# Layernorm, then causal attention plus gated channel mix, with residual

A Trainium2 kernel in raw Bass, and a series of changes to it. Each change is traced through the code, then its result is given.

The kernel runs 16 batches as a software pipeline of 16 slots per batch, one attention head per slot: `run` unrolls a prologue from slot -10 to 5, loops over turns, and unrolls a tail. In each slot Tensor forms the masked-block scores, at most one SIDE entry (a projection, the transpose of the normalised input, or a channel-mix product) into one of two ps_side banks, and the transposes and, in alternate slots, value products or an output projection of heads two to five slots back. Scalar evacuates projections and takes the exponentials, Vector masks, normalises and copies, Pool does small subtractions and products, and Sync moves x and y. All order between engines comes from semaphores, most of whose targets `Slot.count` derives from turn and slot, and a ps_side bank is reused only after the `side_read` semaphore of the entry that `last_in_bank()` finds.

## The reference

~~~python
import numpy as np
import jax
import jax.numpy as jnp
def _softmax(x, axis=-1):
    return jax.nn.softmax(x, axis=axis)
def _gelu(x):
    return jax.nn.gelu(x, approximate=True)
def _silu(x):
    return jax.nn.silu(x)
def _sigmoid(x):
    return jax.nn.sigmoid(x)
def _layernorm(x, axis=-1, eps=1e-05):
    m = jnp.mean(x, axis=axis, keepdims=True)
    v = jnp.var(x, axis=axis, keepdims=True)
    return (x - m) / jnp.sqrt(v + eps)
def _scatter_add(tgt, idx, src, axis=0):
    return tgt.at[idx].add(src)
def _segment_sum(src, seg, n):
    return jax.ops.segment_sum(src, seg, n)
kernel_name = 'mk_prb_d1_jaxref_r8_e2b032'
def setup_inputs(seed: int=0):
    np.random.seed(seed)
    _w = jnp.asarray
    def _L0_attn_setup():
        import jax, jax.numpy as jnp
        import numpy as np
        B, S, E, H, D = (4, 256, 128, 16, 64)
        def _large_negative_number(dtype):
            return jnp.asarray(-0.7 * jnp.finfo(dtype).max, dtype=dtype)
        key = jax.random.key(seed)
        k1, k2, k3 = jax.random.split(key, 3)
        x = jax.random.normal(k1, (B, S, E), dtype=jnp.float32)
        qkv_w = jax.random.normal(k2, (E, H, 3 * D), dtype=jnp.float32) * (1.0 / np.sqrt(E))
        qkv_b = jnp.zeros((H, 3 * D), dtype=jnp.float32)
        out_w = jax.random.normal(k3, (H, D, E), dtype=jnp.float32) * (1.0 / np.sqrt(H * D))
        out_b = jnp.zeros((E,), dtype=jnp.float32)
        return {'x': x, 'qkv_w': qkv_w, 'qkv_b': qkv_b, 'out_w': out_w, 'out_b': out_b}
    _L0_attn_in = _L0_attn_setup()
    def _L0_ffn_setup():
        import jax, jax.numpy as jnp
        import numpy as np
        DIM = 128
        def _reference_tuple_inner(x, W_r, W_k, W_v, mu_r, mu_k):
            B, T, C = x.shape
            x_prev = jnp.concatenate([jnp.zeros((B, 1, C), x.dtype), x[:, :-1, :]], axis=1)
            xr = mu_r * x + (1.0 - mu_r) * x_prev
            xk = mu_k * x + (1.0 - mu_k) * x_prev
            r = jax.nn.sigmoid(jnp.einsum('btc,dc->btd', xr, W_r))
            k = jnp.einsum('btc,dc->btd', xk, W_k)
            k_act = jnp.square(jax.nn.relu(k))
            out = r * jnp.einsum('btc,dc->btd', k_act, W_v)
            new_state = x[:, -1, :]
            return (out, new_state)
        key = jax.random.key(seed)
        ks = jax.random.split(key, 6)
        B, T, C = (8, 256, DIM)
        x = jax.random.normal(ks[0], (B, T, C), dtype=jnp.float32)
        s = 1.0 / np.sqrt(C)
        W_r = jax.random.uniform(ks[1], (C, C), jnp.float32, -s, s)
        W_k = jax.random.uniform(ks[2], (C, C), jnp.float32, -s, s)
        W_v = jax.random.uniform(ks[3], (C, C), jnp.float32, -s, s)
        mu_r = jax.random.uniform(ks[4], (C,), jnp.float32)
        mu_k = jax.random.uniform(ks[5], (C,), jnp.float32)
        return {'x': x, 'W_r': W_r, 'W_k': W_k, 'W_v': W_v, 'mu_r': mu_r, 'mu_k': mu_k}
    _L0_ffn_in = _L0_ffn_setup()
    _d = {'L0_attn_x': _L0_attn_in['x'], 'L0_attn_qkv_w': _L0_attn_in['qkv_w'], 'L0_attn_qkv_b': _L0_attn_in['qkv_b'], 'L0_attn_out_w': _L0_attn_in['out_w'], 'L0_attn_out_b': _L0_attn_in['out_b'], 'L0_ffn_W_r': _L0_ffn_in['W_r'], 'L0_ffn_W_k': _L0_ffn_in['W_k'], 'L0_ffn_W_v': _L0_ffn_in['W_v'], 'L0_ffn_mu_r': _L0_ffn_in['mu_r'], 'L0_ffn_mu_k': _L0_ffn_in['mu_k']}
    _x0 = _d['L0_attn_x']
    _d['L0_attn_x'] = jax.random.normal(jax.random.fold_in(jax.random.key(seed), 1), (16, 256, 128), dtype=_x0.dtype)
    del _x0
    return _d
def reference(L0_attn_x, L0_attn_qkv_w, L0_attn_qkv_b, L0_attn_out_w, L0_attn_out_b, L0_ffn_W_r, L0_ffn_W_k, L0_ffn_W_v, L0_ffn_mu_r, L0_ffn_mu_k):
    def _L0_attn_ref(x, qkv_w, qkv_b, out_w, out_b):
        import jax, jax.numpy as jnp
        import numpy as np
        B, S, E, H, D = (4, 256, 128, 16, 64)
        def _large_negative_number(dtype):
            return jnp.asarray(-0.7 * jnp.finfo(dtype).max, dtype=dtype)
        qkv = jnp.einsum('bse,ehd->bshd', x, qkv_w) + qkv_b
        q, k, v = jnp.split(qkv, 3, axis=-1)
        logits = jnp.einsum('bqhd,bkhd->bhqk', q, k)
        logits = logits / jnp.sqrt(jnp.asarray(q.shape[-1], logits.dtype))
        mask = jnp.tril(jnp.ones((q.shape[1], q.shape[1]), dtype=jnp.bool_))
        logits = jnp.where(mask, logits, _large_negative_number(logits.dtype))
        probs = jax.nn.softmax(logits, axis=-1)
        attn = jnp.einsum('bhqk,bkhd->bqhd', probs, v)
        return jnp.einsum('bqhd,hde->bqe', attn, out_w) + out_b
    def _L0_ffn_ref(x, W_r, W_k, W_v, mu_r, mu_k):
        import jax, jax.numpy as jnp
        import numpy as np
        DIM = 128
        def _reference_tuple_inner(x, W_r, W_k, W_v, mu_r, mu_k):
            B, T, C = x.shape
            x_prev = jnp.concatenate([jnp.zeros((B, 1, C), x.dtype), x[:, :-1, :]], axis=1)
            xr = mu_r * x + (1.0 - mu_r) * x_prev
            xk = mu_k * x + (1.0 - mu_k) * x_prev
            r = jax.nn.sigmoid(jnp.einsum('btc,dc->btd', xr, W_r))
            k = jnp.einsum('btc,dc->btd', xk, W_k)
            k_act = jnp.square(jax.nn.relu(k))
            out = r * jnp.einsum('btc,dc->btd', k_act, W_v)
            new_state = x[:, -1, :]
            return (out, new_state)
        return _reference_tuple_inner(x, W_r, W_k, W_v, mu_r, mu_k)[0]
    x = L0_attn_x
    xn = _layernorm(x, axis=-1)
    x = x + _L0_attn_ref(xn, L0_attn_qkv_w, L0_attn_qkv_b, L0_attn_out_w, L0_attn_out_b) + _L0_ffn_ref(xn, L0_ffn_W_r, L0_ffn_W_k, L0_ffn_W_v, L0_ffn_mu_r, L0_ffn_mu_k)
    return x
_drawn_inputs = setup_inputs
def setup_inputs(seed=0):
    import zlib
    import numpy as np
    out = dict(_drawn_inputs(seed))
    spreads = {'L0_attn_qkv_b': (0.0, 0.1), 'L0_attn_out_b': (0.0, 0.1)}
    factors = {'L0_ffn_W_r': 3.264, 'L0_ffn_mu_r': 6.42}
    for name, (base, spread) in spreads.items():
        noise = np.random.default_rng([zlib.crc32(name.encode()), seed]).standard_normal(out[name].shape)
        drawn = base * np.exp(spread * noise) if base else spread * noise
        out[name] = jnp.asarray(drawn.astype(out[name].dtype))
    for name, factor in factors.items():
        out[name] = (out[name] * factor).astype(out[name].dtype)
    return out
~~~

## The kernel

This version passes the check below.

~~~python
from contextlib import ExitStack
import concourse.bass as bass
from concourse import mybir
ALU = mybir.AluOpType
ACT = mybir.ActivationFunctionType
F32 = mybir.dt.float32
F32R = mybir.dt.float32r
P = 128
BATCHES, TOKENS, E = 16, 256, 128
HEADS, D = 16, 64
PAIRS = HEADS // 2
QB = TOKENS // P
SPLIT = P + TOKENS
CAUSAL = P + TOKENS
HALF = HEADS * D // 2
EPS = 1e-5
MASKED = -0.7 * 3.4028234663852886e38
HIGHEST = 3.4e38
SLOTS = HEADS
TURN = 6
TURN_LAG, PV_LAG, OUT_LAG = 2, 3, 4
SIDE = {0: ("v", 0, 1), 1: ("qk", 4), 2: ("mix_rk",), 3: ("qk", 5), 4: ("v", 1, 0), 5: ("qk", 6),
        6: ("mix_v",), 7: ("qk", 7), 8: ("v", 1, 1), 9: ("xT",), 11: ("qk", 0), 12: ("qk", 1),
        13: ("v", 0, 0), 14: ("qk", 2), 15: ("qk", 3)}
KINDS = {s[0] for s in SIDE.values()}
FIRST = 9
START = 6 - SLOTS
HALVES = (slice(0, D), slice(D, P))
CHUNKS = (slice(0, 4), slice(4, 8), slice(8, 16))
HI_AT = (-10, -9, -6)
LO_AT = (-9, -7, -4)
def chunk_of(head):
    return next(n for n, heads in enumerate(CHUNKS) if head < heads.stop)
class Slot:
    def __init__(self, turn, c):
        self.turn, self.c = turn, c
        self.t = c % SLOTS
    def back(self, n):
        return Slot(self.turn, self.c - n)
    def number(self):
        return self.turn * SLOTS + self.c if isinstance(self.turn, int) else None
    def batch(self, ahead=0):
        n = self.number()
        return n is None or 0 <= n // SLOTS + ahead < BATCHES
    def side_exists(self):
        return self.t in SIDE and self.batch(self.t >= FIRST)
    def count(self, per_window, so_far):
        return self.turn * per_window + (self.c // SLOTS) * per_window + so_far
    def heads(self):
        return self.count(SLOTS, self.t + 1)
    def pairs(self):
        return self.count(PAIRS, self.t // 2 + 1)
    def side(self, kind):
        slots = [s for s, what in SIDE.items() if what[0] == kind]
        return self.count(len(slots), sum(s >= FIRST for s in slots) + sum(s <= self.t for s in slots))
    def last_in_bank(self):
        return next(s for s in (self.back(n) for n in range(2, SLOTS, 2)) if s.t in SIDE)
def build(nc, x, xT, qkv_w, qkv_b, out_w, out_b, w_r, w_k, w_v, mu_r, mu_k, outT):
    with ExitStack() as ctx:
        def sb(name, shape, dt=F32):
            return ctx.enter_context(nc.sbuf_tensor(name, shape, dt))
        def bank(name):
            return ctx.enter_context(nc.psum_tensor(name, [P, 512], F32))
        def sem(name):
            return ctx.enter_context(nc.semaphore(name))
        wqkv = sb("wqkv", [E, HEADS, 3 * D])
        wq = [sb("wq_hi", [E, HEADS, D], F32R), sb("wq_lo", [E, HEADS, D], F32R)]
        wk = [sb("wk_hi", [E, HEADS, D], F32R), sb("wk_lo", [E, HEADS, D], F32R)]
        wv = [sb("wv_hi", [E, HEADS, D], F32R), sb("wv_lo", [E, HEADS, D], F32R)]
        bias = sb("bias", [P, 3, PAIRS])
        wo = sb("wo", [P, PAIRS, E])
        bo = sb("bo", [E, 1])
        wr_sb, wk_sb, wv_sb = sb("mix_wr", [E, E]), sb("mix_wk", [E, E]), sb("mix_wv", [E, E])
        mu = sb("mu", [E, 2])
        ident = sb("ident", [P, P])
        mask = sb("mask", [P, CAUSAL])
        rsqrt_exp = sb("rsqrt_exp", [P, QB])
        eps = sb("eps", [P, QB])
        clear = sb("clear", [P, 5])
        x_in = sb("x_in", [P, QB, E])
        stats = sb("stats", [P, QB, 6])
        mean_var = sb("mean_var", [P, QB, 2])
        var_eps = sb("var_eps", [P, QB])
        rstd = sb("rstd", [P, QB])
        xn = sb("xn", [P, QB, E])
        xnT = sb("xnT", [E, 1 + TOKENS])
        xnT_hi, xnT_lo = sb("xnT_hi", [E, TOKENS], F32R), sb("xnT_lo", [E, TOKENS], F32R)
        qk = sb("qk", [P, PAIRS, 2 * TOKENS])
        stack = sb("stack", [P, HEADS, SPLIT], F32R)
        q_lo = sb("q_lo", [P, PAIRS, P], F32R)
        v = sb("v", [P, QB, HEADS * D])
        x_res = sb("x_res", [E, TOKENS])
        x_step = sb("x_step", [E, TOKENS])
        x_mix = sb("x_mix", [E, 2, TOKENS])
        r_tanh = sb("r_tanh", [E, TOKENS])
        k_relu = sb("k_relu", [E, TOKENS])
        k_act = sb("k_act", [E, TOKENS])
        gated = sb("gated", [E, TOKENS])
        rest = sb("rest", [E, TOKENS])
        y = sb("y", [E, TOKENS])
        scores = sb("scores", [P, 2, CAUSAL])
        neg_top = sb("neg_top", [P, 4, QB])
        probs = sb("probs", [P, 4, CAUSAL])
        total = sb("total", [P, 4, QB])
        inv_total = sb("inv_total", [P, 4, QB])
        probsT = sb("probsT", [P, 4, CAUSAL])
        attnT = sb("attnT", [P, 2, TOKENS])
        ps_scores = [bank("ps_scores0"), bank("ps_scores1")]
        ps_turn = [bank("ps_turn0"), bank("ps_turn1")]
        ps_attn = bank("ps_attn")
        ps_out = bank("ps_out")
        ps_side = [bank("ps_side0"), bank("ps_side1")]
        qkv_w_in = [sem(f"qkv_w_in{n}") for n in range(len(CHUNKS))]
        small_in = sem("small_in")
        weights_in = sem("weights_in")
        x_in_loaded = sem("x_in_loaded")
        x_res_loaded = sem("x_res_loaded")
        y_free = sem("y_free")
        mask_parts = sem("mask_parts")
        consts_ready = sem("consts_ready")
        hi_ready = sem("hi_ready")
        weights_split = sem("weights_split")
        stats_done = sem("stats_done")
        mean_done = sem("mean_done")
        var_done = sem("var_done")
        rstd_done = sem("rstd_done")
        xn_done = sem("xn_done")
        xnT_done = sem("xnT_done")
        xnT_hi_done = sem("xnT_hi_done")
        xnT_split = sem("xnT_split")
        side_done = {k: sem(f"side_{k}_done") for k in sorted(KINDS)}
        qk_ready = sem("qk_ready")
        qk_hi_ready = sem("qk_hi_ready")
        q_lo_even, q_lo_odd = sem("q_lo_even"), sem("q_lo_odd")
        k_lo_even = sem("k_lo_even")
        qk_lo_ready = sem("qk_lo_ready")
        v_ready = sem("v_ready")
        step_done = sem("step_done")
        mix_done = sem("mix_done")
        relu_done = sem("relu_done")
        k_act_done = sem("k_act_done")
        gated_done = sem("gated_done")
        residue_done = sem("residue_done")
        scores_done = sem("scores_done")
        masked_done = sem("masked_done")
        exp_done = sem("exp_done")
        inv_done = sem("inv_done")
        norm_done = sem("norm_done")
        turned = sem("turned")
        probsT_even = sem("probsT_even")
        probsT_odd = sem("probsT_odd")
        pv_done = sem("pv_done")
        attnT_done = sem("attnT_done")
        out_done = sem("out_done")
        y_done = sem("y_done")
        side_read = {"xT": xnT_done, "qk": qk_ready, "v": v_ready, "mix_rk": relu_done, "mix_v": gated_done}
        block = ctx.enter_context(nc.Block())
        SMALL_LOADS, WEIGHT_LOADS, CONSTS = 4, 4, 5
        BLOCK_COLS = [slice(0, P), slice(P, CAUSAL)]
        def wait(eng, signal, n):
            if not isinstance(n, int) or n > 0:
                eng.wait_ge(signal, n)
        def run(eng, slot_work, last=SLOTS + OUT_LAG):
            for c in range(START, TURN):
                slot_work(Slot(0, c))
            with eng.Fori(0, BATCHES - 1) as turn:
                for c in range(TURN, TURN + SLOTS):
                    slot_work(Slot(turn, c))
            for c in range(TURN, last + 1):
                slot_work(Slot(BATCHES - 1, c))
        def rows(first):
            return x[first, :].rearrange("(b p) e -> p b e", p=P)
        @block.sync
        def _(sync):
            sync.dma_start(x_in[:], rows(slice(0, TOKENS))).then_inc(x_in_loaded, 16)
            for n, heads in enumerate(CHUNKS):
                sync.dma_start(wqkv[:, heads, :], qkv_w[:, heads, :]).then_inc(qkv_w_in[n], 16)
            sync.dma_start(wr_sb[:], w_r).then_inc(weights_in, 16)
            sync.dma_start(wk_sb[:], w_k).then_inc(weights_in, 16)
            sync.dma_start(wv_sb[:], w_v).then_inc(weights_in, 16)
            sync.dma_start(wo[:], out_w.rearrange("(c p) e -> p c e", p=P)).then_inc(weights_in, 16)
            sync.dma_start(x_res[:], xT[:, 0:TOKENS]).then_inc(x_res_loaded, 16)
            sync.wait_ge(xn_done, 1)
            sync.dma_start(x_in[:], rows(slice(TOKENS, 2 * TOKENS))).then_inc(x_in_loaded, 16)
            def load_x(done, tokens):
                sync.wait_ge(xn_done, done)
                sync.dma_start(x_in[:], rows(tokens)).then_inc(x_in_loaded, 16)
            def load_residual(done, tokens):
                sync.wait_ge(residue_done, done)
                sync.dma_start(x_res[:], xT[:, tokens]).then_inc(x_res_loaded, 16)
            def store(done, tokens):
                sync.wait_ge(y_done, done)
                sync.dma_start(outT[:, tokens], y[:]).then_inc(y_free, 16)
            with sync.Fori(2, BATCHES) as b:
                load_x(b, bass.ds(b * TOKENS, TOKENS))
                load_residual(b - 1, bass.ds(b * TOKENS - TOKENS, TOKENS))
                store(b - 1, bass.ds(b * TOKENS - 2 * TOKENS, TOKENS))
            end = BATCHES * TOKENS
            load_residual(BATCHES - 1, slice(end - TOKENS, end))
            store(BATCHES - 1, slice(end - 2 * TOKENS, end - TOKENS))
            store(BATCHES, slice(end - TOKENS, end))
            sync.wait_ge(y_free, 16 * (BATCHES + 1))
        @block.gpsimd
        def _(pool):
            pool.memset(ident[:], 0.0).then_inc(mask_parts, 1)
            pool.memset(mask[:], 0.0).then_inc(mask_parts, 1)
            pool.memset(xnT[:, 0:1], 0.0).then_inc(mask_parts, 1)
            pool.memset(y[:], 0.0).then_inc(y_free, 16)
            pool.memset(rsqrt_exp[:], -0.5).then_inc(consts_ready, 1)
            pool.memset(eps[:], EPS).then_inc(consts_ready, 1)
            pool.wait_ge(mask_parts, 3)
            pool.affine_select(out=ident[:], in_=ident[:], compare_op=ALU.not_equal, fill=1.0, base=0,
                               pattern=[[-1, P]], channel_multiplier=1).then_inc(consts_ready, 1)
            for diagonal in (slice(0, P), slice(CAUSAL - P, CAUSAL)):
                pool.affine_select(out=mask[:, diagonal], in_=mask[:, diagonal], compare_op=ALU.is_ge,
                                   fill=MASKED, base=0, pattern=[[-1, P]],
                                   channel_multiplier=1).then_inc(consts_ready, 1)
            pool.wait_ge(consts_ready, CONSTS)
            def slot_work(s):
                last = s.back(1)
                if last.t in SIDE and SIDE[last.t][0] == "qk" and last.side_exists():
                    p = SIDE[last.t][1]
                    wait(pool, qk_hi_ready, last.side("qk"))
                    done = last.side("qk")
                    wait(pool, qk_lo_ready, s.back(2).side("qk"))
                    before = None
                    for n, (own, other) in enumerate((HALVES, HALVES[::-1])):
                        if before is not None:
                            wait(pool, before, done)
                        upper = stack[own, 2 * p + n, 0:P].bitcast(F32)
                        before = (q_lo_even, q_lo_odd)[n]
                        pool.tensor_tensor(q_lo[own, p, :], qk[own, p, P:TOKENS], upper,
                                           ALU.subtract).then_inc(before, 1)
                    for n, (own, other) in enumerate((HALVES, HALVES[::-1])):
                        wait(pool, before, done)
                        upper = stack[own, 2 * p + n, P:].bitcast(F32)
                        before = (k_lo_even, qk_lo_ready)[n]
                        pool.tensor_tensor(stack[other, 2 * p + n, P:], qk[own, p, TOKENS:], upper,
                                           ALU.subtract).then_inc(before, 1)
                if s.t == 6 and s.batch(1):
                    wait(pool, mean_done, s.count(1, 2))
                    wait(pool, qk_lo_ready, last.side("qk"))
                    pool.tensor_tensor(var_eps[:], mean_var[:, :, 1], eps[:], ALU.add).then_inc(var_done, 1)
                    wait(pool, var_done, s.count(1, 2))
                    wait(pool, xn_done, s.count(1, 1))
                    pool.tensor_tensor(rstd[:], var_eps[:], rsqrt_exp[:], ALU.pow).then_inc(rstd_done, 1)
                if s.t == 10 and s.batch(1):
                    wait(pool, xnT_done, s.count(1, 2))
                    wait(pool, qk_lo_ready, last.side("qk"))
                    wait(pool, mix_done, s.count(1, 1))
                    pool.tensor_tensor(x_step[:], xnT[:, 1:], xnT[:, 0:TOKENS],
                                       ALU.subtract).then_inc(step_done, 1)
                if s.t == 3 and s.batch():
                    wait(pool, qk_lo_ready, last.side("qk"))
                    wait(pool, relu_done, s.count(1, 1))
                    pool.tensor_tensor(k_act[:], k_relu[:], k_relu[:], ALU.mult).then_inc(k_act_done, 1)
            run(pool, slot_work)
        @block.tensor
        def _(pe):
            pe.wait_ge(consts_ready, CONSTS)
            def split_product(out, weights, acts):
                parts = ((0, 0), (0, 1), (1, 0))
                for n, (a, b) in enumerate(parts):
                    mm = pe.matmul(out, weights[a], acts[b], start=(n == 0), stop=(n == len(parts) - 1))
                return mm
            def side_work(s):
                kind, *what = SIDE[s.t]
                out = ps_side[s.t % 2]
                ahead = s.t >= FIRST
                last = s.last_in_bank()
                if last.side_exists():
                    last_kind = SIDE[last.t][0]
                    wait(pe, side_read[last_kind], last.side(last_kind))
                if kind == "xT":
                    wait(pe, xn_done, s.count(1, 2))
                    for b in range(QB):
                        mm = pe.transpose(out[:, b * P:(b + 1) * P], xn[:, b, :], ident[:])
                elif kind == "qk":
                    if s.number() is not None and s.number() < TURN:
                        pe.wait_ge(weights_split, 3 * chunk_of(2 * what[0]) + 2)
                    wait(pe, xnT_split, s.count(1, 1 + ahead))
                    pair = slice(2 * what[0], 2 * what[0] + 2)
                    acts = (xnT_hi[:], xnT_lo[:])
                    split_product(out[:, 0:TOKENS], [w[:, pair, :] for w in wq], acts)
                    mm = split_product(out[:, TOKENS:2 * TOKENS], [w[:, pair, :] for w in wk], acts)
                elif kind == "v":
                    half, b = what
                    if s.number() is not None and s.number() < TURN:
                        pe.wait_ge(weights_split, 3 * chunk_of((half + 1) * PAIRS - 1) + 3)
                    wait(pe, xnT_split, s.count(1, 1 + ahead))
                    tokens = slice(b * P, (b + 1) * P)
                    heads = slice(half * PAIRS, (half + 1) * PAIRS)
                    mm = split_product(out[:], (xnT_hi[:, tokens], xnT_lo[:, tokens]),
                                       [w[:, heads, :] for w in wv])
                elif kind == "mix_rk":
                    wait(pe, mix_done, s.count(1, 1))
                    if s.number() == s.t:
                        pe.wait_ge(weights_in, 16 * WEIGHT_LOADS)
                    pe.matmul(out[:, 0:TOKENS], wr_sb[:], x_mix[:, 0, :], start=True, stop=True)
                    mm = pe.matmul(out[:, TOKENS:2 * TOKENS], wk_sb[:], x_mix[:, 1, :], start=True, stop=True)
                elif kind == "mix_v":
                    wait(pe, k_act_done, s.count(1, 1))
                    mm = pe.matmul(out[:, 0:TOKENS], wv_sb[:], k_act[:], start=True, stop=True)
                mm.then_inc(side_done[kind], 1)
            def slot_work(s):
                if s.batch():
                    pair, at = s.t // 2, HALVES[s.t % 2]
                    wait(pe, qk_lo_ready, s.pairs())
                    wait(pe, masked_done, s.back(2).heads())
                    out = ps_scores[s.t % 2]
                    pe.matmul(out[:, 0:P], qk[at, pair, 0:P], qk[at, pair, TOKENS:TOKENS + P],
                              start=True, stop=True)
                    pe.matmul(out[:, P:CAUSAL], stack[:, s.t, 0:P], stack[:, s.t, P:], start=True, stop=False)
                    pe.matmul(out[:, P:CAUSAL], q_lo[at, pair, :], stack[at, s.t, P:],
                              start=False, stop=True).then_inc(scores_done, 1)
                if s.side_exists():
                    side_work(s)
                u = s.back(TURN_LAG)
                if u.batch():
                    wait(pe, norm_done, u.heads())
                    wait(pe, (probsT_even, probsT_odd)[u.t % 2], u.back(2).pairs())
                    for k in range(CAUSAL // P):
                        cols = slice(k * P, (k + 1) * P)
                        mm = pe.transpose(ps_turn[u.t % 2][:, cols], probs[:, u.t % 4, cols], ident[:])
                    mm.then_inc(turned, 1)
                u = s.back(PV_LAG)
                if u.batch() and u.t % 2:
                    wait(pe, probsT_even, u.pairs())
                    wait(pe, probsT_odd, u.pairs())
                    wait(pe, v_ready, u.count(4, 2 if u.t < PAIRS else 4))
                    wait(pe, attnT_done, u.back(2).pairs())
                    for k, (queries, cols) in enumerate(((slice(0, TOKENS), slice(0, TOKENS)),
                                                         (slice(P, TOKENS), slice(TOKENS, CAUSAL)))):
                        for n in range(2):
                            h = u.t - 1 + n
                            mm = pe.matmul(ps_attn[D * n:D * n + D, queries], v[:, k, h * D:(h + 1) * D],
                                           probsT[:, h % 4, cols], start=(k == 0), stop=(k == QB - 1))
                    mm.then_inc(pv_done, 1)
                u = s.back(OUT_LAG)
                if u.batch() and u.t % 2:
                    j = u.t // 2
                    wait(pe, attnT_done, u.pairs())
                    if j == 0:
                        wait(pe, y_done, u.count(1, 0))
                    pe.matmul(ps_out[:, 0:TOKENS], wo[:, j, :], attnT[:, j % 2, :],
                              start=(j == 0), stop=(j == PAIRS - 1)).then_inc(out_done, 1)
            run(pe, slot_work)
        @block.scalar
        def _(act):
            act.dma_start(bias[:], qkv_b).then_inc(small_in, 16)
            act.dma_start(mu[:, 0:1], mu_r).then_inc(small_in, 16)
            act.dma_start(mu[:, 1:2], mu_k).then_inc(small_in, 16)
            act.dma_start(bo[:], out_b).then_inc(small_in, 16)
            def upper_weights(c):
                heads = CHUNKS[c]
                act.wait_ge(qkv_w_in[c], 16)
                for n, w in enumerate((wq, wk, wv)):
                    act.copy(w[0][:, heads, :], wqkv[:, heads, n * D:(n + 1) * D]).then_inc(hi_ready, 1)
            def side_work(s):
                kind, *what = SIDE[s.t]
                out = ps_side[s.t % 2]
                if kind == "qk":
                    p = what[0]
                    wait(act, side_done["qk"], s.side("qk"))
                    for n, cols in enumerate((slice(0, TOKENS), slice(TOKENS, 2 * TOKENS))):
                        last = act.activation(qk[:, p, cols], out[:, cols], ACT.Identity, bias=bias[:, n, p:p + 1])
                    last.then_inc(qk_ready, 1)
                elif kind == "v":
                    half, b = what
                    wait(act, side_done["v"], s.side("v"))
                    act.copy(v[:, b, half * HALF:(half + 1) * HALF], out[:]).then_inc(v_ready, 1)
                elif kind == "xT":
                    wait(act, side_done["xT"], s.side("xT"))
                    wait(act, mix_done, s.count(1, 1))
                    wait(act, xnT_split, s.count(1, 1))
                    if s.number() is not None and s.number() < 0:
                        act.wait_ge(mask_parts, 3)
                    act.copy(xnT[:, 1:], out[:, 0:TOKENS]).then_inc(xnT_done, 1)
                elif kind == "mix_rk":
                    wait(act, side_done["mix_rk"], s.side("mix_rk"))
                    wait(act, gated_done, s.count(1, 0))
                    act.activation(r_tanh[:], out[:, 0:TOKENS], ACT.Tanh, scale=0.5)
                    act.activation(k_relu[:], out[:, TOKENS:2 * TOKENS],
                                   ACT.Relu).then_inc(relu_done, 1)
            def slot_work(s):
                u = s.back(OUT_LAG)
                if u.batch() and u.t % 2:
                    wait(act, pv_done, u.pairs())
                    act.activation(attnT[:, u.t // 2 % 2, :], ps_attn[:, 0:TOKENS], ACT.Identity,
                                   bias=bias[:, 2, u.t // 2:u.t // 2 + 1]).then_inc(attnT_done, 1)
                if s.side_exists():
                    side_work(s)
                u = s.back(TURN_LAG)
                if u.batch() and u.t % 2:
                    wait(act, turned, u.heads())
                    wait(act, pv_done, u.back(4).pairs())
                    act.copy(probsT[:, u.t % 4, :], ps_turn[1][:, 0:CAUSAL]).then_inc(probsT_odd, 1)
                if s.batch():
                    ring = s.t % 4
                    wait(act, masked_done, s.heads())
                    wait(act, turned, s.back(4).heads())
                    for b, cols in enumerate(BLOCK_COLS):
                        last = act.activation(probs[:, ring, cols], scores[:, s.t % 2, cols], ACT.Exp,
                                              bias=neg_top[:, ring, b:b + 1], scale=-1.0,
                                              accum_out=total[:, ring, b:b + 1])
                    last.then_inc(exp_done, 1)
                if s.number() in HI_AT:
                    upper_weights(HI_AT.index(s.number()))
                if s.number() == HI_AT[-1]:
                    act.wait_ge(small_in, 16 * SMALL_LOADS)
            run(act, slot_work)
        @block.vector
        def _(dve):
            def lower_weights(c):
                heads = CHUNKS[c]
                for n, w in enumerate((wq, wk, wv)):
                    dve.wait_ge(hi_ready, 3 * c + n + 1)
                    dve.tensor_tensor(w[1][:, heads, :], wqkv[:, heads, n * D:(n + 1) * D],
                                      w[0][:, heads, :].bitcast(F32), ALU.subtract).then_inc(weights_split, 1)
            def side_work(s):
                last = s.back(1)
                if last.t in SIDE and SIDE[last.t][0] == "qk" and last.side_exists():
                    p = SIDE[last.t][1]
                    wait(dve, qk_ready, last.side("qk"))
                    for n, (own, other) in enumerate((HALVES, HALVES[::-1])):
                        dve.tensor_copy(stack[own, 2 * p + n, :], qk[own, p, P:])
                        last_part = dve.tensor_copy(stack[other, 2 * p + n, 0:P], qk[own, p, P:TOKENS])
                    last_part.then_inc(qk_hi_ready, 1)
                if s.t == 4 and s.batch(-1):
                    wait(dve, out_done, s.count(PAIRS, 0))
                    wait(dve, residue_done, s.count(1, 0))
                    wait(dve, y_free, s.count(16, 0))
                    dve.scalar_tensor_tensor(out=y[:], in0=ps_out[:, 0:TOKENS], scalar=bo[:, 0:1],
                                             in1=rest[:], op0=ALU.add, op1=ALU.add).then_inc(y_done, 1)
                if s.t == 6 and s.batch(1):
                    wait(dve, x_in_loaded, s.count(16, 32))
                    for b in range(QB):
                        last = dve.bn_stats(stats[:, b, :], x_in[:, b, :])
                    last.then_inc(stats_done, 1)
                    wait(dve, stats_done, s.count(1, 2))
                    wait(dve, rstd_done, s.count(1, 1))
                    dve.memset(clear[:, 4:5], 0.0)
                    for b in range(QB):
                        last = dve.bn_aggr(mean_var[:, b, :], stats[:, b, :])
                    last.then_inc(mean_done, 1)
                if s.t == 7 and s.batch():
                    wait(dve, side_done["mix_v"], s.count(1, 1))
                    dve.scalar_tensor_tensor(out=gated[:], in0=r_tanh[:], scalar=1.0, in1=ps_side[0][:, 0:TOKENS],
                                             op0=ALU.add, op1=ALU.mult).then_inc(gated_done, 1)
                if s.t == 7 and s.batch(1):
                    wait(dve, rstd_done, s.count(1, 2))
                    wait(dve, side_done["xT"], s.count(1, 1))
                    for b in range(QB):
                        last = dve.tensor_scalar(xn[:, b, :], x_in[:, b, :], mean_var[:, b, 0:1],
                                                 rstd[:, b:b + 1], ALU.subtract, ALU.mult)
                    last.then_inc(xn_done, 1)
                if s.t == 13 and s.batch():
                    wait(dve, gated_done, s.count(1, 1))
                    wait(dve, x_res_loaded, s.count(16, 16))
                    dve.scalar_tensor_tensor(out=rest[:], in0=gated[:], scalar=0.5, in1=x_res[:],
                                             op0=ALU.mult, op1=ALU.add).then_inc(residue_done, 1)
                if s.t == 9 and s.batch(1):
                    wait(dve, xnT_done, s.count(1, 2))
                    dve.tensor_copy(xnT_hi[:], xnT[:, 1:]).then_inc(xnT_hi_done, 1)
                    wait(dve, xnT_hi_done, s.count(1, 2))
                    dve.tensor_tensor(xnT_lo[:], xnT[:, 1:], xnT_hi[:].bitcast(F32),
                                      ALU.subtract).then_inc(xnT_split, 1)
                if s.t == 14 and s.batch(1):
                    wait(dve, step_done, s.count(1, 2))
                    wait(dve, side_done["mix_rk"], s.count(1, 1))
                    for n in range(2):
                        last = dve.scalar_tensor_tensor(out=x_mix[:, n, :], in0=x_step[:], scalar=mu[:, n:n + 1],
                                                        in1=xnT[:, 0:TOKENS], op0=ALU.mult, op1=ALU.add)
                    last.then_inc(mix_done, 1)
            def slot_work(s):
                if s.batch():
                    wait(dve, scores_done, s.heads())
                    wait(dve, exp_done, s.back(2).heads())
                    dve.memset(clear[:, s.t % 4:s.t % 4 + 1], 0.0)
                    for b, cols in enumerate(BLOCK_COLS):
                        last = dve.tensor_tensor_reduce(scores[:, s.t % 2, cols], ps_scores[s.t % 2][:, cols],
                                                        mask[:, cols], -D ** -0.5, HIGHEST, ALU.add, ALU.min,
                                                        neg_top[:, s.t % 4, b:b + 1])
                    last.then_inc(masked_done, 1)
                n = s.back(1)
                if n.batch():
                    wait(dve, exp_done, n.heads())
                    dve.reciprocal(inv_total[:, n.t % 4, :], total[:, n.t % 4, :]).then_inc(inv_done, 1)
                u = s.back(TURN_LAG)
                if u.batch() and u.t % 2 == 0:
                    wait(dve, turned, u.heads())
                    wait(dve, pv_done, u.back(4).pairs())
                    dve.tensor_copy(probsT[:, u.t % 4, :], ps_turn[0][:, 0:CAUSAL]).then_inc(probsT_even, 1)
                if n.batch():
                    wait(dve, inv_done, n.heads())
                    for b, cols in enumerate(BLOCK_COLS):
                        block_probs = probs[:, n.t % 4, cols]
                        last = dve.tensor_scalar(block_probs, block_probs, inv_total[:, n.t % 4, b:b + 1], None,
                                                 ALU.mult)
                    last.then_inc(norm_done, 1)
                side_work(s)
                if s.number() in LO_AT:
                    lower_weights(LO_AT.index(s.number()))
                if s.number() == LO_AT[1]:
                    dve.wait_ge(small_in, 16 * SMALL_LOADS)
                    dve.wait_ge(consts_ready, CONSTS)
            run(dve, slot_work)
def kernel(L0_attn_x, L0_attn_qkv_w, L0_attn_qkv_b, L0_attn_out_w, L0_attn_out_b,
           L0_ffn_W_r, L0_ffn_W_k, L0_ffn_W_v, L0_ffn_mu_r, L0_ffn_mu_k):
    import numpy as np
    from concourse import bacc
    from concourse.bass_utils import run_bass_kernel_spmd
    flat = np.asarray(L0_attn_x).reshape(BATCHES * TOKENS, E)
    by_pair = np.asarray(L0_attn_qkv_b).reshape(PAIRS, 2, 3, D).transpose(1, 3, 2, 0).reshape(P, 3, PAIRS)
    arrays = {
        "x": flat, "xT": flat.T, "qkv_w": L0_attn_qkv_w, "qkv_b": by_pair,
        "out_w": np.asarray(L0_attn_out_w).reshape(HEADS * D, E), "out_b": np.asarray(L0_attn_out_b).reshape(E, 1),
        "w_r": np.asarray(L0_ffn_W_r).T, "w_k": np.asarray(L0_ffn_W_k).T, "w_v": np.asarray(L0_ffn_W_v).T,
        "mu_r": np.asarray(L0_ffn_mu_r).reshape(E, 1), "mu_k": np.asarray(L0_ffn_mu_k).reshape(E, 1),
    }
    arrays = {name: np.ascontiguousarray(a) for name, a in arrays.items()}
    nc = bacc.Bacc("TRN2", target_bir_lowering=False, num_devices=1)
    args = [nc.dram_tensor(name, a.shape, F32, kind="ExternalInput").ap() for name, a in arrays.items()]
    outT = nc.dram_tensor("outT", (E, BATCHES * TOKENS), F32, kind="ExternalOutput").ap()
    build(nc, *args, outT)
    r = run_bass_kernel_spmd(nc, [arrays], core_ids=[0])
    return np.ascontiguousarray(r.results[0]["outT"].T).reshape(BATCHES, TOKENS, E)
~~~

## The check

Each version is built for the chip and then run in the instruction-level simulator with its race detector on. The run must end, and the outputs must be finite and agree with the reference within bounds. A version can fail by a data race (a PSUM bank conflict among them), a semaphore race, a deadlock, NaN or inf, wrong values, a read of memory that it has not written, or a refusal by the build. The simulator fills memory that was never written with NaN and refuses most reads of bytes that still belong to an earlier tile.

## Change 1, to the kernel above

~~~diff
--- before.py
+++ after.py
@@ -19,9 +19,9 @@
 SLOTS = HEADS
 TURN = 6
 TURN_LAG, PV_LAG, OUT_LAG = 2, 3, 4
-SIDE = {0: ("v", 0, 1), 1: ("qk", 4), 2: ("mix_rk",), 3: ("qk", 5), 4: ("v", 1, 0), 5: ("qk", 6),
-        6: ("mix_v",), 7: ("qk", 7), 8: ("v", 1, 1), 9: ("xT",), 11: ("qk", 0), 12: ("qk", 1),
-        13: ("v", 0, 0), 14: ("qk", 2), 15: ("qk", 3)}
+SIDE = {0: ("v", 0, 1), 1: ("qk", 4), 2: ("qk", 5), 3: ("mix_rk",), 4: ("qk", 6), 5: ("mix_v",),
+        6: ("qk", 7), 7: ("v", 1, 0), 8: ("v", 1, 1), 9: ("xT",), 11: ("qk", 0), 12: ("qk", 1),
+        13: ("qk", 2), 14: ("qk", 3), 15: ("v", 0, 0)}
 KINDS = {s[0] for s in SIDE.values()}
 FIRST = 9
 START = 6 - SLOTS
~~~

The change permutes the SIDE table, moving mix_rk to slot 3, mix_v to slot 5 and several qk and v entries, and leaves the engines' slot-numbered code as printed. Two things are to be checked: whether the ps_side bank that the gated instruction reads is the bank that mix_v writes, and whether every wait chosen through last_in_bank() can be met before the engine it depends on stalls.

`mix_v` now stands at slot 5, so Tensor's `out = ps_side[s.t % 2]` sends it to ps_side[1]. The Vector instruction at `s.t == 7` still takes `in1=ps_side[0][:, 0:TOKENS]`. Bank 0 was last written at slot 6 by `("qk", 7)`, whose columns 0 to 255 are the query product of heads 14 and 15 without bias. Vector's slot 7 has already waited for that pair's qk_ready, so the query product is what lies there.

At slot 7 Tensor has `("v", 1, 0)` for bank 1. Its `last_in_bank()` is slot 5, so it waits for gated_done. The slot 7 scores precede `side_work(s)`, so Vector gets scores_done and reaches the gated instruction. `mix_v` needs relu_done from Scalar's slot 3 and k_act_done from Pool's slot 3, both behind. No circle forms, and Tensor cannot refill bank 0 at slot 8 before gated_done.

Vector thus reads the query product undisturbed in every batch. `gated` is (r_tanh + 1) times that product, `rest` adds half of it to x_res, and y carries wrong values out.

Verdict: it gives wrong values.

Result: the version gave wrong values.

~~~text
output 0 (16, 256, 128): relative error 6.561e-01 (under 2e-2 is asked for); farthest at (11, 143, 109): 3.6565210819244385 for -0.7214284539222717
~~~

## Change 2, to the kernel above

~~~diff
--- before.py
+++ after.py
@@ -19,9 +19,9 @@
 SLOTS = HEADS
 TURN = 6
 TURN_LAG, PV_LAG, OUT_LAG = 2, 3, 4
-SIDE = {0: ("v", 0, 1), 1: ("qk", 4), 2: ("mix_rk",), 3: ("qk", 5), 4: ("v", 1, 0), 5: ("qk", 6),
-        6: ("mix_v",), 7: ("qk", 7), 8: ("v", 1, 1), 9: ("xT",), 11: ("qk", 0), 12: ("qk", 1),
-        13: ("v", 0, 0), 14: ("qk", 2), 15: ("qk", 3)}
+SIDE = {0: ("v", 0, 1), 1: ("qk", 4), 2: ("qk", 5), 3: ("mix_rk",), 4: ("qk", 6), 5: ("mix_v",),
+        6: ("qk", 7), 7: ("v", 1, 0), 8: ("v", 1, 1), 9: ("xT",), 11: ("qk", 0), 12: ("qk", 1),
+        13: ("qk", 2), 14: ("qk", 3), 15: ("v", 0, 0)}
 KINDS = {s[0] for s in SIDE.values()}
 FIRST = 9
 START = 6 - SLOTS
@@ -250,7 +250,7 @@
                     wait(pool, mix_done, s.count(1, 1))
                     pool.tensor_tensor(x_step[:], xnT[:, 1:], xnT[:, 0:TOKENS],
                                        ALU.subtract).then_inc(step_done, 1)
-                if s.t == 3 and s.batch():
+                if s.t == 4 and s.batch():
                     wait(pool, qk_lo_ready, last.side("qk"))
                     wait(pool, relu_done, s.count(1, 1))
                     pool.tensor_tensor(k_act[:], k_relu[:], k_relu[:], ALU.mult).then_inc(k_act_done, 1)
@@ -432,6 +432,10 @@
                     wait(dve, y_free, s.count(16, 0))
                     dve.scalar_tensor_tensor(out=y[:], in0=ps_out[:, 0:TOKENS], scalar=bo[:, 0:1],
                                              in1=rest[:], op0=ALU.add, op1=ALU.add).then_inc(y_done, 1)
+                if s.t == 5 and s.batch():
+                    wait(dve, side_done["mix_v"], s.count(1, 1))
+                    dve.scalar_tensor_tensor(out=gated[:], in0=r_tanh[:], scalar=1.0, in1=ps_side[1][:, 0:TOKENS],
+                                             op0=ALU.add, op1=ALU.mult).then_inc(gated_done, 1)
                 if s.t == 6 and s.batch(1):
                     wait(dve, x_in_loaded, s.count(16, 32))
                     for b in range(QB):
@@ -443,10 +447,6 @@
                     for b in range(QB):
                         last = dve.bn_aggr(mean_var[:, b, :], stats[:, b, :])
                     last.then_inc(mean_done, 1)
-                if s.t == 7 and s.batch():
-                    wait(dve, side_done["mix_v"], s.count(1, 1))
-                    dve.scalar_tensor_tensor(out=gated[:], in0=r_tanh[:], scalar=1.0, in1=ps_side[0][:, 0:TOKENS],
-                                             op0=ALU.add, op1=ALU.mult).then_inc(gated_done, 1)
                 if s.t == 7 and s.batch(1):
                     wait(dve, rstd_done, s.count(1, 2))
                     wait(dve, side_done["xT"], s.count(1, 1))
@@ -465,7 +465,7 @@
                     wait(dve, xnT_hi_done, s.count(1, 2))
                     dve.tensor_tensor(xnT_lo[:], xnT[:, 1:], xnT_hi[:].bitcast(F32),
                                       ALU.subtract).then_inc(xnT_split, 1)
-                if s.t == 14 and s.batch(1):
+                if s.t == 12 and s.batch(1):
                     wait(dve, step_done, s.count(1, 2))
                     wait(dve, side_done["mix_rk"], s.count(1, 1))
                     for n in range(2):
~~~

The change permutes the SIDE table and moves the k_act product to slot 4, the gated instruction to slot 5 with ps_side[1], and the x_mix update to slot 12. Two things are to be checked: whether the x_mix write follows step_done and the last mix_rk read of x_mix, and whether ps_side[1] holds the mix_v result until gated_done is signalled.

For batch b, Vector at `s.t == 12` waits for step_done at `s.count(1, 2)`, which is b+2, and for side_done["mix_rk"] at b+1. Pool adds to step_done once in the prologue and once per turn at slot 10, so b+2 is this turn's x_step. The (b+1)th mix_rk is slot 3 of this batch. Its increment sits on the second of two matmuls, and the Trainium skill's page "TensorE: Matmul & The Clock Gate" states that matmuls start and end in program order, so both halves of x_mix have been read. The next mix_rk waits for mix_done at b+2, which this update supplies.

`mix_v` at slot 5 writes ps_side[5 % 2], bank 1, and the gated instruction reads ps_side[1] after side_done["mix_v"] reaches b+1. The chain behind it only runs forward: relu_done from Scalar's slot 3, k_act_done from Pool's slot 4, then the product. The next entry in bank 1 is `("v", 1, 0)` at slot 7. Its `last_in_bank()` is slot 5, so Tensor waits for gated_done at b+1, and the result stays until it is read.

Verdict: it passes the check.

Result: the version passed the check.

## Change 3, to the kernel above

~~~diff
--- before.py
+++ after.py
@@ -443,10 +443,6 @@
                     for b in range(QB):
                         last = dve.bn_aggr(mean_var[:, b, :], stats[:, b, :])
                     last.then_inc(mean_done, 1)
-                if s.t == 7 and s.batch():
-                    wait(dve, side_done["mix_v"], s.count(1, 1))
-                    dve.scalar_tensor_tensor(out=gated[:], in0=r_tanh[:], scalar=1.0, in1=ps_side[0][:, 0:TOKENS],
-                                             op0=ALU.add, op1=ALU.mult).then_inc(gated_done, 1)
                 if s.t == 7 and s.batch(1):
                     wait(dve, rstd_done, s.count(1, 2))
                     wait(dve, side_done["xT"], s.count(1, 1))
@@ -465,7 +461,7 @@
                     wait(dve, xnT_hi_done, s.count(1, 2))
                     dve.tensor_tensor(xnT_lo[:], xnT[:, 1:], xnT_hi[:].bitcast(F32),
                                       ALU.subtract).then_inc(xnT_split, 1)
-                if s.t == 14 and s.batch(1):
+                if s.t == 12 and s.batch(1):
                     wait(dve, step_done, s.count(1, 2))
                     wait(dve, side_done["mix_rk"], s.count(1, 1))
                     for n in range(2):
~~~

The change removes the Vector instruction at slot 7 that writes gated and moves the x_mix update from slot 14 to slot 12. Two things are to be checked: whether the x_mix update at slot 12 follows step_done and the previous mix_rk read, and whether every wait on gated_done is matched by an increment and every read of gated by a write.

At slot 12 of batch b the x_mix update waits for step_done at b+2 and side_done["mix_rk"] at b+1. Pool raises the first at slot 10 of this turn, and Tensor raises the second at slot 2 with the last matmul that reads x_mix. Both lie behind slot 12, so the earlier position holds.

The removed Vector block held `.then_inc(gated_done, 1)`, the one line adding to gated_done. Waits on it stay. `mix_v` is at slot 6 in bank 0, and the next entry there is `("v", 1, 1)` at slot 8. `last_in_bank()` returns slot 6, so in batch 0 Tensor waits for gated_done to reach 1; it stays 0.

That wait stands in `side_work(s)`, after the slot 8 scores and before the slot 8 transposes. Scalar's slot 8 waits for the fourth value projection, behind it. Vector's slot 8 passes scores_done, then waits for the seventh `turned`, from those transposes. Pool's slot 8 waits for the eighth qk_hi_ready, which Vector raises later in slot 8. Sync waits for residue_done from Vector's slot 13, where `gated` would be read unwritten. All engines are parked: a deadlock.

Verdict: it deadlocks.

Result: the version deadlocked.

~~~text
DeadlockException: Deadlock detected!
simulate(): machine quiescent with 6 timeline(s) still parked — deadlock:
  The program has branches, so an instruction said to be still to come may never run.
  Core 0: PE is stuck at I-540 (EventSemaphore, just before kernel.py:264): gated_done (Sem136) is 0 and must be >= 1. Nothing found on this core adds to it.
  Core 0: ACT is stuck at I-1203 (TensorCopy, kernel.py:371): side_v_done (Sem123) is 3 and must be >= 4. PE I-543 (Matmult, kernel.py:264) would add 1, but comes 3 instructions after I-540, where PE is stuck; 4 more instructions would add to it.
[cut]
~~~
